# A change to a kernel

A Trainium2 kernel in raw Bass. Each change is traced through the code before it is run; then its result is given, and at the end why.

## The inputs

From the reference program:

~~~python
kernel_name = 'mk_decoder_postln_d1_seqx_r4_0a7646'
~~~

The reference program's inputs, by name, type and shape:

~~~text
x: float32 [2, 512, 256]
ctx_768: float32 [2, 1024, 192]
mask_BxS_bk0: bool [2, 512]
L0_attn_Wq: float32 [256, 256]
L0_attn_bq: float32 [256]
L0_attn_Wk: float32 [256, 256]
L0_attn_bk: float32 [256]
L0_attn_Wv: float32 [256, 256]
L0_attn_bv: float32 [256]
L0_attn_Wo: float32 [256, 256]
L0_attn_bo: float32 [256]
L0_xattn_Wq: float32 [256, 256]
L0_xattn_Wkv: float32 [512, 192]
L0_ffn_W_r: float32 [256, 256]
L0_ffn_W_k: float32 [256, 256]
L0_ffn_W_v: float32 [256, 256]
L0_ffn_mu_r: float32 [256]
L0_ffn_mu_k: float32 [256]
~~~

## The kernel

This version passes the check below. Parts that the changes do not touch are left out, as marked.

~~~python
from contextlib import ExitStack
import concourse.bass as bass
from concourse import mybir
F32 = mybir.dt.float32
BF16 = mybir.dt.bfloat16
I32 = mybir.dt.int32
U8 = mybir.dt.uint8
ALU = mybir.AluOpType
ACT = mybir.ActivationFunctionType
AX = mybir.AxisListType.X
P = 128
B, S, D = 2, 512, 256
H, HD = 16, 16
S2, DC = 1024, 192
CC = D // P
XC = 96
QT = S // P
KB = S // P
XKB = S2 // P
HG = 4
UNITS = H // HG
PAIRS = H // 2
VW = HD + 1
EPS = 1e-5
QSCALE = float(HD) ** -0.5
Q_PARTS = (0, 0, 0, 1, 1, 2)
K_PARTS = (2, 0, 1, 0, 1, 0)
SPLIT_ROWS = HD * len(Q_PARTS)
MAX_ROW = SPLIT_ROWS
MAX_ROWS = 2 * HG
CROSS_ROWS = SPLIT_ROWS + MAX_ROWS
SELF_ROWS = CROSS_ROWS + 3
PRING = 6
SELF_A = B * PAIRS
CROSS_A = B * UNITS
SELF_U = B * UNITS
LAST = QT - 1
def plan():
    at_step = list(range(SELF_A + UNITS)) + [None, None] + list(range(SELF_A + UNITS, SELF_A + CROSS_A))
    when = {a: s for s, a in enumerate(at_step) if a is not None}
    last_step = max(when.values()) + 3
    def proj(w, b, halves=1):
        return [("proj", w, b, dc, half) for dc in range(CC) for half in range(halves)]
    def two(kind, b):
        return [(kind, b, n) for n in range(2)]
    order = [("proj", "q", 0, 0, 0), ("proj", "k", 0, 0, 0)]
    xval = [[("xval", b, n) for n in range(XKB // 2)] for b in range(B)]
    split = (proj("q", 0) + proj("k", 0))[1::2] + proj("q", 1) + proj("k", 1) + proj("x", 0, 2) + proj("x", 1, 2)
    split[3], split[4] = split[4], split[3]
    beside = two("val", 0) + [None] + xval[0] + [("ctxsum", 0), ("mean", 0)] + two("val", 1) + [("ctxsum", 1)]
    early = {0: [split[0], beside[0], split[1]], 1: [split[2], beside[1]], 2: [split[3], beside[3]],
             3: [split[4], beside[4]], 4: [split[5], beside[5]], 5: [split[6], beside[6]],
             6: [split[7], ("ctxsum", 0), ("mean", 0)], 7: [split[8], ("val", 1, 0)], 8: [split[9], ("val", 1, 1)],
             9: [("ctxsum", 1), ("bias", 0), split[10]], 10: [split[11], ("bias", 1)], 11: [split[12]], 12: [split[13]]}
    first = when[SELF_A - 1] + 3
    placed = {
        first - 7: {1: two("attnT", 0), 5: two("wo", 0)},
        first - 6: {1: [("lnA", 1, 0)], 5: [("lnB", 1, 0)]},
        first - 5: {1: two("x1T", 0), 5: proj("c", 0), 7: [("qxread", 0)]},
        first - 4: {1: [("fill", 0)]},
        first + 1: {0: two("attnT", 1), 2: [xval[1][0]], 3: two("wo", 1), 5: [("lnA", 1, 1)], 6: [xval[1][1]]},
        first + 2: {0: [("lnB", 1, 1), xval[1][2]], 1: two("x1T", 1), 2: [xval[1][3]], 4: proj("c", 1),
                    5: [("qxread", 1)], 6: [("mean", 1)]},
        first + 3: {1: [("fill", 1)]},
        first + 4: {6: [("select", 0), ("rare", 0)], 7: [("lnA", 2, 0)]},
        first + 5: {2: [("lnB", 2, 0)], 4: two("x2T", 0), 5: [("mixA", 0)], 7: [("mixB", 0)]},
        first + 6: {1: two("fk", 0), 4: two("fr", 0), 7: [("fv", 0, 0)]},
        first + 7: {1: [("fv", 0, 1)], 2: [("lnA", 3, 0)], 6: [("lnB", 3, 0)]},
    }
    for s in range(last_step + 1):
        todo = early.get(s, [])
        for i in range(8):
            if s < len(at_step) and at_step[s] is not None:
                order.append(("A", at_step[s], i))
            a = next((a for a in when if when[a] == s - 2), None)
            if a is not None:
                order.append(("B", a, i))
            m = next((a for a in when if when[a] == s - 1), None)
            if i == 3 and m is not None:
                order.append(("M", m))
            if i in (1, 4, 6) and todo:
                order.append(todo.pop(0))
            order += placed.get(s, {}).get(i, [])
            if s >= 4 and s % 2 == 0 and (s - 4) // 2 < SELF_U and 2 <= i < 2 + KB:
                u = (s - 4) // 2
                order.append(("C", u, i - 2))
                if i == 1 + KB:
                    order += [("O", u)]
            if s >= 4 and s % 2 == 0 and (s - 4) // 2 < SELF_U and i == 6:
                order.append(("norm", (s - 4) // 2))
                if s == PAIRS + 2:
                    order.append(("kxread", 0))
            c = next((a for a in when if when[a] == s - 3 and a >= SELF_A), None)
            if c is not None:
                u = SELF_U + c - SELF_A
                if i < 4:
                    order += [("C", u, 2 * i), ("C", u, 2 * i + 1)]
                if i == 3:
                    order.append(("O", u))
                if i == 5:
                    order.append(("norm", u))
        if s == when[SELF_A - 1] + 2:
            order.append(("kxread", 1))
    b = B - 1
    order += [("select", b), ("rare", b), ("lnA", 2, b), ("lnB", 2, b)] + two("x2T", b) + [("mixA", b), ("mixB", b)]
    order += two("fk", b) + two("fr", b) + two("fv", b) + [("lnA", 3, b), ("lnB", 3, b)]
    return order
def decoder_layer(nc, x, xT, ctxT, mask, wqk, cols, wv, bv, wo, bo, xwqT, xwkvT, wrT, wkT, wvT, k_rows, q_rows, ident,
                  out):
    order = plan()
    items = [e for e in order if e[0] in ("proj", "val", "xval", "mean", "norm", "attnT", "wo", "x1T", "x2T", "fk",
                                          "fr", "fv")]
    nth = {e: n for n, e in enumerate(items)}
    ON_ACT = ("xval", "mean", "attnT", "x1T", "x2T", "fk", "fr")
    rank = {}
    for e in items:
        rank[e] = sum(1 for f in items[:nth[e] + 1] if (f[0] in ON_ACT) == (e[0] in ON_ACT))
    splits = [e for e in items if e[0] == "proj"]
    split_no = {e: k for k, e in enumerate(splits)}
    ln_no = {e[1:]: n + 1 for n, e in enumerate(e for e in order if e[0] == "lnA")}
    def fast(e):
        return e[1] == "c" or e in splits[:2]
    split_rank = {e: sum(1 for f in splits[:split_no[e] + 1] if fast(f) == fast(e)) for e in splits}
    ctx = ExitStack()
    with ctx:
        def sb(name, shape, dt=F32):
            return ctx.enter_context(nc.sbuf_tensor(name, shape, dt))
        def ps(name, shape, dt=F32):
            return ctx.enter_context(nc.psum_tensor(name, shape, dt))
        def sem(name):
            return ctx.enter_context(nc.semaphore(name))
        ops = [sb(f"ops{b}", [P, 2, H, S], BF16) for b in range(B)]
        kx = [ops[b][:, :, :, :].rearrange("p a h t -> p (a h t)").rearrange("p (h t) -> p h t", h=H) for b in range(B)]
        probs = sb("probs", [P, PRING * KB * S])
        pself = probs[:, :].rearrange("p (r k t) -> p r k t", r=PRING, k=KB)
        pcross = probs[:, :].rearrange("p (u j k t) -> p u j k t", u=3, j=HG, k=XKB)
        RARE = 2
        v_self = sb("v_self", [P, B * KB * H * VW])
        vs = v_self[:, :].rearrange("p (b k h d) -> p b k h d", b=B, k=KB, h=H)
        v_cross = sb("v_cross", [P, B, XKB, H, VW])
        x_sb = sb("x_sb", [P, B, QT, D])
        xT_sb = sb("xT_sb", [P, B, CC, S])
        ctx_sb = sb("ctx_sb", [P, 2, S2])
        attn = sb("attn", [P, B, QT, D])
        w_qk = sb("w_qk", [P, CC, 2 * D])
        w_v, w_o, w_xq = (sb(f"w{n}", [P, CC, D]) for n in ("v", "o", "xq"))
        w_kv = sb("w_kv", [XC, 2, 2 * D])
        qx0 = sb("qx0", [P, H, P], BF16)
        qx = [qx0[:, :, :], w_qk[:, :, :].rearrange("p c n -> p (c n)").bitcast(BF16).rearrange("p (h t) -> p h t", h=H)]
        q32 = sb("q32", [P, 2, S])
        parts = sb("parts", [P, 2, 3, S], BF16)
        outT = sb("outT", [P, S])
        identf = sb("identf", [P, P])
        identb = sb("identb", [P, P], BF16)
        cols_sb = sb("cols_sb", [P, 4, CC])
        bq_c, bk_c, mur_c, muk_c = (cols_sb[:, n, :] for n in range(4))
        bv_r, bo_r = sb("bv_r", [P, D]), sb("bo_r", [P, D])
        om_r, om_k = sb("om_r", [P, CC]), sb("om_k", [P, CC])
        meanv = sb("meanv", [P, B, D])
        csum = sb("csum", [XC, 2])
        csum_r = sb("csum_r", [XC, 2, P])
        mx = sb("mx", [P, 2, 8])
        mparts = sb("mparts", [P, 2, QT, HG, 2], BF16)
        rden = sb("rden", [P, QT, HG])
        stats = sb("stats", [P, QT, 6])
        mv = sb("mv", [P, QT, 2])
        ve = sb("ve", [P, QT])
        rstd = sb("rstd", [P, QT])
        nhalf = sb("nhalf", [P, QT])
        minus = sb("minus", [P, HG])
        mask_q = sb("mask_q", [P, B, QT], U8)
        mask_row = sb("mask_row", [1, B, QT, P], U8)
        live = sb("live", [1, B, QT])
        weight = sb("weight", [1, B, QT])
        behind = sb("behind", [1, B])
        count_i = sb("count_i", [1, B], I32)
        xm = sb("xm", [P, HG, 2])
        xmax = sb("xmax", [P, HG])
        xres = sb("xres", [P, HG])
        xparts = sb("xparts", [P, HG, 2], BF16)
        xrd = sb("xrd", [P, HG])
        cmax = sb("cmax", [P, HG])
# ... lines 183 to 188 left out
        def in_room(t):
            n = B * CC * t
            a = room[:, cursor[0]:cursor[0] + n].rearrange("p (b c t) -> p b c t", b=B, c=CC)
            cursor[0] += n
            return a
# ... lines 194 to 199 left out
        GROUPS = len(Q_PARTS)
        scr = {w: nc.dram_tensor(f"scr_{w}", [B, CC, GROUPS, HD, H // CC, S2 if w == "x" else S], BF16).ap()
# ... lines 202 to 206 left out
        INIT = 7
# ... lines 208 to 226 left out
        X = [{n: sem(f"x{n}{b}") for n in ("a_full", "a_max", "max2", "parts", "turned", "rows", "b_full", "exp", "c_done",
                                           "outT", "n_full", "n_done")} for b in range(B)]
        XTOT = {"a_full": 32, "a_max": 32, "parts": 12, "max2": 4, "turned": 4, "rows": 4, "b_full": 32, "exp": 32, "c_done": 4,
# ... lines 230 to 232 left out
        def bank(e):
            return psN[:, nth[e] % 2, :]
        def wait_emptied(eng, e):
            eng.wait_ge(act_emptied if e[0] in ON_ACT else dve_emptied, rank[e])
        def wait_split(eng, e):
            eng.wait_ge(dve_split if fast(e) else pool_split, split_rank[e])
        def wait_written(eng, k):
            eng.wait_ge(scr_written[k % 2], 16 * 3 * (k // 2 + 1))
        def cross(a):
            return (a - SELF_A) // UNITS, (a - SELF_A) % UNITS
        job = []
        for s in range(UNITS + 2):
            for i in range(8):
                if s < UNITS:
                    job.append(("A", s, i))
                if i < 4 and s >= 2:
                    job += [("C", s - 2, 2 * i), ("C", s - 2, 2 * i + 1)]
                if i == 3:
                    if s >= 2:
                        job += [("O", s - 2), ("norm", s - 2)]
                    if 1 <= s <= UNITS:
                        job.append(("M", s - 1))
                if i >= 4 and 1 <= s <= UNITS:
                    job.append(("B", s - 1, i - 4))
            if 1 <= s <= UNITS:
                job += [("B", s - 1, i) for i in range(4, 8)]
        def rare_tiles(eng, b, first=None):
            eng.wait_ge(count_ready, 1)
            count = eng.value_load(count_i[0:1, b:b + 1], min_val=0, max_val=QT - 1)
            with eng.If(count > 0):
                if first:
                    first()
                with eng.Fori(0, count) as n:
                    def at(name, c):
                        return n * XTOT[name] + c
                    eng.wait_ge(gate[b], n + 1)
                    eng.sem_inc(passed, 1)
                    yield (LAST - 1) - n, at
                if first:
                    eng.memset(gate_pad[:, :], 0.0).then_inc(rare_over[b], 1)
                eng.wait_ge(rare_over[b], 1)
        block = ctx.enter_context(nc.Block())
        @block.sync
        def _(sp):
            def load(dst, src, s):
                sp.dma_start(dst, src).then_inc(s, 16)
            def wide(w):
                return w.rearrange("(c p) n -> p c n", p=P)
            def stacked(w, b, dc):
                return scr[w][b, dc].rearrange("g d h t -> (g d) h t")
# ... lines 283 to 289 left out
            load(w_kv[:, :, :], xwkvT.rearrange("(c p) n -> p c n", p=XC), in_ctx)
            for e in order:
                if e[0] == "proj":
                    _, w, b, dc, half = e
                    k = split_no[e]
# ... lines 295 to 303 left out
                    if w == "k":
                        for op, split in ((0, k - 1), (1, k)):
                            wait_written(sp, split)
                            load(ops[b][0:SPLIT_ROWS, op, 8 * dc:8 * dc + 8, :], stacked("qk"[op], b, dc), rows_in[b][dc])
                elif e == ("ctxsum", 1):
                    sp.wait_ge(bank_full, nth[("mean", 0)] + 1)
                    sp.wait_ge(csum_ready, 1)
                    load(ctx_sb[0:XC, :, :], ctxT[1].rearrange("(c p) t -> p c t", p=XC), in_ctx)
                elif e[0] == "kxread":
                    b = e[1]
                    last = split_no[("proj", "x", b, CC - 1, 1)]
                    wait_written(sp, last)
                    wait_written(sp, last - 1)
                    sp.wait_ge(b_full, 8 * PAIRS * (b + 1))
                    for dc in range(CC):
                        load(kx[b][0:SPLIT_ROWS, 8 * dc:8 * dc + 8, :], stacked("x", b, dc), kx_in[b])
                        load(kx[b][MAX_ROW:CROSS_ROWS, :, dc * S:dc * S + S], k_rows[0:MAX_ROWS, :, :], kx_in[b])
                elif e[0] == "qxread":
                    b = e[1]
                    last = split_no[("proj", "c", b, CC - 1, 0)]
                    wait_written(sp, last)
                    wait_written(sp, last - 1)
                    for dc in range(CC):
                        load(qx[b][0:SPLIT_ROWS, 8 * dc:8 * dc + 8, :], stacked("c", b, dc)[:, :, LAST * P:S], qx_in[b])
                    if b == B - 1:
                        sp.wait_ge(c_done, SELF_U)
                        for dst, src in ((w_k2, wkT), (w_r, wrT), (w_v2, wvT)):
                            load(dst, wide(src), in_ffn)
                elif e[0] == "rare":
                    b = e[1]
                    for t, at in rare_tiles(sp, b):
                        for dc in range(CC):
                            load(qx[b][0:SPLIT_ROWS, 8 * dc:8 * dc + 8, :], stacked("c", b, dc)[:, :, bass.ts(t, P)],
                                 qx_in[b])
                elif e[0] == "lnB" and e[1] == 3:
                    sp.wait_ge(ln_done, ln_no[e[1:]])
                    load(out[e[2]].rearrange("(q p) d -> p q d", p=P), x_sb[:, e[2], :, :], stored)
            sp.wait_ge(stored, 16 * B)
        @block.gpsimd
        def _(pool):
            steps = [0]
            def step(ins):
                steps[0] += 1
                ins.then_inc(pool_step, 1)
                pool.wait_ge(pool_step, steps[0])
# ... lines 349 to 352 left out
            pool.memset(nhalf[:, :], -0.5).then_inc(init_done, 1)
            for e in order:
                if e[0] == "bias":
                    b = e[1]
                    pool.wait_ge(in_late, 16 * 5)
                    for q in range(QT):
                        ins = pool.tensor_tensor(x_sb[:, b, q, :], x_sb[:, b, q, :], bo_r[:, :], ALU.add)
                    ins.then_inc(residual, 1)
                elif e[0] == "proj" and not fast(e):
                    k = split_no[e]
                    pool.wait_ge(dve_emptied, rank[e])
# ... lines 364 to 369 left out
                    pool.tensor_tensor(pt[:, 2, :], v, pt[:, 1, :], ALU.subtract).then_inc(pool_split, 1)
                elif e[0] == "lnA":
                    pool.wait_ge(init_done, INIT)
                    pool.wait_ge(var_ready, ln_no[e[1:]])
# ... lines 374 to 392 left out
        def _(act):
# ... lines 394 to 403 left out
            act.dma_start(bo_r[:, :], bo.rearrange("(a n) -> a n", a=1).broadcast_to([P, D])).then_inc(in_late, 16)
            act.dma_start(w_o[:, :, :], wo.rearrange("(c p) n -> p c n", p=P)).then_inc(in_late, 16)
            act.dma_start(w_xq[:, :, :], xwqT.rearrange("(c p) n -> p c n", p=P)).then_inc(in_late, 16)
            act.wait_ge(in_ident, 16)
            act.activation(identb[:, :], identf[:, :], ACT.Copy).then_inc(init_done, 1)
            for e in order:
                kind = e[0]
                if kind == "B":
                    _, a, i = e
                    n = 8 * a + i
                    if a < SELF_A:
                        head = 2 * a + i // 4
                        if i % 4 == 0 and head >= PRING:
                            act.wait_ge(c_done, (head - PRING) // HG + 1)
                        dst = pself[:, head % PRING, i % 4, :]
                    else:
                        u = a - SELF_A + SELF_U
                        if i == 0:
                            act.wait_ge(c_done, u - 1)
# ... lines 423 to 426 left out
                elif kind == "M":
                    a = e[1]
                    act.wait_ge(max_turned, a + 1)
                    if a < SELF_A:
                        b, h = a // PAIRS, 2 * (a % PAIRS)
                        act.activation(ops[b][MAX_ROW:CROSS_ROWS, 0, h:h + 2, :],
                                       psT[0:MAX_ROWS, a % 2, :].unsqueeze(1).broadcast_to([MAX_ROWS, 2, S]), ACT.Copy)\
# ... lines 434 to 439 left out
                elif kind == "O":
                    u = e[1]
                    act.wait_ge(c_done, u + 1)
                    if u >= 1:
                        act.wait_ge(bank_full, nth[("norm", u - 1)] + 1)
                    w = S if u < SELF_U else P
                    act.activation(outT[:, 0:w], psC[:, 0:w], ACT.Copy).then_inc(outT_ready, 1)
                elif kind in ON_ACT:
                    act.wait_ge(bank_full, nth[e] + 1)
                    bk_ = bank(e)
                    if kind == "xval":
                        _, b, i = e
                        for j in range(2):
                            ins = act.activation(v_cross[:, b, 2 * i + j, :, 0:HD],
                                                 bk_[:, j * D:j * D + D].rearrange("p (h d) -> p h d", h=H), ACT.Copy)
                    elif kind == "mean":
                        ins = act.activation(meanv[:, e[1], :], bk_[:, 0:D], ACT.Copy)
                    elif kind == "x2T":
                        ins = act.activation(x2T[:, e[1], e[2], 1:S + 1], bk_, ACT.Copy)
                    elif kind == "fr":
                        ins = act.activation(attn[:, e[1], 2 * e[2]:2 * e[2] + 2, :].rearrange("p q d -> p (q d)"), bk_,
                                             ACT.Tanh, scale=0.5)
                    else:
                        ins = act.activation(xT_sb[:, e[1], e[2], :], bk_, ACT.Relu if kind == "fk" else ACT.Copy)
                    ins.then_inc(act_emptied, 1)
                elif kind == "fill":
                    b = e[1]
                    act.wait_ge(bank_full, nth[("attnT", b, CC - 1)] + 1)
                    wait_emptied(act, ("mean", b))
                    act.activation(attn[:, b, :, :], meanv[:, b, :].unsqueeze(1).broadcast_to([P, QT, D]), ACT.Copy)\
                       .then_inc(filled, 1)
                elif kind == "mixA":
                    b = e[1]
                    wait_emptied(act, ("x2T", b, CC - 1))
                    act.wait_ge(om_ready, 2)
                    act.wait_ge(pad_ready, 1)
                    for om, mixed in ((om_k, xk), (om_r, xr)):
                        for cc in range(CC):
                            act.activation(mixed[:, b, cc, :], x2T[:, b, cc, 0:S], ACT.Copy, scale=om[:, cc:cc + 1])\
                               .then_inc(mix_prev, 1)
                elif kind == "rare":
                    b = e[1]
                    for t, at in rare_tiles(act, b):
                        for f in job:
                            if f[0] == "B":
                                _, g, i = f
                                act.wait_ge(X[b]["b_full"], at("b_full", 8 * g + i + 1))
                                if g >= 1 and i == 0:
                                    act.wait_ge(X[b]["c_done"], at("c_done", g))
                                act.activation(pcross[:, RARE, i // 2, 4 * (i % 2):4 * (i % 2) + 4, :]
                                               .rearrange("p k t -> p (k t)"), psB[:, i % 2, :], ACT.Exp)\
                                   .then_inc(X[b]["exp"], 1)
                            elif f[0] == "M":
                                g = f[1]
                                act.wait_ge(X[b]["turned"], at("turned", g + 1))
                                act.activation(qx[b][MAX_ROW:CROSS_ROWS, HG * g:HG * g + HG, :],
                                               psT[0:MAX_ROWS, 0, 0:P].unsqueeze(1).broadcast_to([MAX_ROWS, HG, P]),
                                               ACT.Copy).then_inc(X[b]["rows"], 1)
                            elif f[0] == "O":
                                g = f[1]
                                act.wait_ge(X[b]["c_done"], at("c_done", g + 1))
                                if g >= 1:
                                    act.wait_ge(X[b]["n_full"], at("n_full", g))
                                act.activation(outT[:, 0:P], psC[:, 0:P], ACT.Copy).then_inc(X[b]["outT"], 1)
        @block.vector
        def _(dve):
            steps = [0]
            def step(ins):
                steps[0] += 1
                ins.then_inc(dve_step, 1)
                dve.wait_ge(dve_step, steps[0])
            dve.memset(psC[:, :], 0.0).then_inc(init_done, 1)
            for at_e, e in enumerate(order):
                kind = e[0]
                if e == ("A", 0, 0):
                    for q in range(QT):
                        ins = dve.memset(weight[0:1, :, q:q + 1], float(QT - 1 - q))
                    dve.wait_ge(in_mask, 32)
                    step(dve.tensor_reduce(live[0:1, :, :], mask_row[0:1, :, :, :], AX, ALU.max))
                    step(dve.tensor_tensor(live[0:1, :, :], live[0:1, :, :], weight[0:1, :, :], ALU.mult))
                    step(dve.tensor_reduce(behind[0:1, :], live[0:1, :, :], AX, ALU.max))
                    dve.tensor_scalar(count_i[0:1, :], behind[0:1, :], 0.0, None, ALU.add).then_inc(count_ready, 1)
                    dve.wait_ge(in_qk, 16 * 3)
                    dve.tensor_scalar(om_r[:, :], mur_c, -1.0, 1.0, ALU.mult, ALU.add).then_inc(om_ready, 1)
                    dve.tensor_scalar(om_k[:, :], muk_c, -1.0, 1.0, ALU.mult, ALU.add).then_inc(om_ready, 1)
                if kind == "A":
                    _, a, i = e
                    n = 8 * a + i
                    if i == 0 and a >= 2:
                        dve.wait_ge(max_parts, a - 1)
                    dve.wait_ge(a_full, n + 1)
                    dve.tensor_reduce(mx[:, a % 2, i:i + 1], psA[:, n % 2, :], AX, ALU.max).then_inc(a_max, 1)
                elif kind == "M":
                    a = e[1]
                    m = mx[:, a % 2, :].rearrange("p (j q) -> p j q", j=2 if a < SELF_A else HG)
                    dve.wait_ge(a_max, 8 * (a + 1))
                    if a < 2:
                        dve.wait_ge(init_done, INIT)
                    else:
                        dve.wait_ge(max_turned, a - 1)
                    if a < SELF_A:
                        j = 2 * (a % 2)
                        o = [mparts[:, a % 2, :, j:j + 2, part].rearrange("p q j -> p j q") for part in range(2)]
                    else:
                        dve.wait_ge(max_parts, a)
                        step(dve.tensor_reduce(cmax[:, :], m, AX, ALU.max))
                        m = cmax[:, :]
                        o = [mparts[:, a % 2, 0, :, part] for part in range(2)]
                    step(dve.tensor_scalar(o[0], m, -1.0, None, ALU.mult))
                    dve.scalar_tensor_tensor(out=o[1], in0=m, scalar=-1.0, in1=o[0], op0=ALU.mult, op1=ALU.subtract)\
                       .then_inc(max_parts, 1)
                elif kind == "ctxsum":
                    b = e[1]
                    dve.wait_ge(in_ctx, 16 * (2 + b))
                    step(dve.tensor_reduce(csum[:, :], ctx_sb[0:XC, :, :], AX, ALU.add))
                    if b:
                        dve.wait_ge(bank_full, nth[("mean", 0)] + 1)
                    dve.tensor_scalar(csum_r[:, :, :], csum[:, :].unsqueeze(2).broadcast_to([XC, 2, P]), 1.0 / S2,
                                      None, ALU.mult).then_inc(csum_ready, 1)
                elif kind == "fk":
                    wait_emptied(dve, e)
                    act_ = xT_sb[:, e[1], e[2], :]
                    dve.tensor_tensor(act_, act_, act_, ALU.mult).then_inc(squared, 1)
                elif kind in ("proj", "val", "norm", "wo", "fv"):
                    dve.wait_ge(bank_full, nth[e] + 1)
                    bk_ = bank(e)
                    if kind == "proj":
                        _, w, b, dc, half = e
                        k = split_no[e]
                        if k >= 2:
                            wait_split(dve, splits[k - 2])
                        v, pt = q32[:, k % 2, :], parts[:, k % 2, :, :]
                        if w == "q":
                            ins = dve.tensor_scalar(v, bk_, bq_c[:, dc:dc + 1], QSCALE, ALU.add, ALU.mult)
                        elif w == "k":
                            ins = dve.tensor_scalar(v, bk_, bk_c[:, dc:dc + 1], None, ALU.add)
                        else:
                            ins = dve.tensor_scalar(v, bk_, QSCALE if w == "c" else 1.0, None, ALU.mult)
                        ins.then_inc(dve_emptied, 1)
                        if fast(e):
                            dve.wait_ge(dve_emptied, rank[e])
                            if k >= 2:
                                wait_written(dve, k - 2)
                            step(dve.tensor_copy(pt[:, 0, :], v))
                            step(dve.tensor_tensor(v, v, pt[:, 0, :], ALU.subtract))
                            step(dve.tensor_copy(pt[:, 1, :], v))
                            dve.tensor_tensor(pt[:, 2, :], v, pt[:, 1, :], ALU.subtract).then_inc(dve_split, 1)
                    elif kind == "val":
                        _, b, half = e
                        dve.wait_ge(in_v, 16 * 3)
                        for j in range(2):
                            ins = dve.tensor_tensor(vs[:, b, 2 * half + j, :, 0:HD],
                                                    bk_[:, j * D:j * D + D].rearrange("p (h d) -> p h d", h=H),
                                                    bv_r[:, :].rearrange("p (h d) -> p h d", h=H), ALU.add)
                        ins.then_inc(dve_emptied, 1)
                    elif kind == "norm":
                        u = e[1]
                        tiles = QT if u < SELF_U else 1
                        b, g = u % SELF_U // UNITS, u % UNITS
                        turned = bk_.rearrange("p (q j c) -> p q j c", q=QT, j=HG)
                        if u:
                            wait_emptied(dve, ("norm", u - 1))
                        step(dve.reciprocal(rden[:, 0:tiles, :], turned[:, 0:tiles, :, HD]))
                        for q in range(tiles):
                            dst = attn[:, b, q, :] if u < SELF_U else tile_att[:, b, :]
                            ins = dve.tensor_tensor(
                                dst[:, 64 * g:64 * g + 64].rearrange("p (j d) -> p j d", j=HG),
                                turned[:, q, :, 0:HD], rden[:, q, :].unsqueeze(2).broadcast_to([P, HG, HD]), ALU.mult)
                        ins.then_inc(dve_emptied, 1)
                    elif kind == "wo":
                        _, b, half = e
                        dve.wait_ge(residual, b + 1)
                        r = x_sb[:, b, 2 * half:2 * half + 2, :].rearrange("p q d -> p (q d)")
                        dve.tensor_tensor(r, bk_, r, ALU.add).then_inc(dve_emptied, 1)
                    else:
# ... lines 615 to 621 left out
                        step(dve.scalar_tensor_tensor(out=r, in0=sl, scalar=0.5, in1=r, op0=ALU.mult, op1=ALU.add))
                elif kind == "lnA":
                    _, which, b = e
                    n = ln_no[e[1:]]
                    if which == 1:
                        wait_emptied(dve, ("wo", b, 1))
                    if which == 2:
                        dve.wait_ge(filled, b + 1)
# ... lines 630 to 637 left out
                    step(ins)
                    dve.tensor_scalar(ve[:, :], mv[:, :, 1], EPS, None, ALU.add).then_inc(var_ready, 1)
                elif kind == "lnB":
                    _, which, b = e
                    n = ln_no[e[1:]]
# ... lines 643 to 647 left out
                elif kind == "select":
                    b = e[1]
                    dve.wait_ge(filled, b + 1)
                    wait_emptied(dve, ("norm", SELF_U + UNITS * b + UNITS - 1))
                    step(dve.copy_predicated(attn[:, b, LAST, :], mask_q[:, b, LAST:QT].broadcast_to([P, D]),
                                             tile_att[:, b, :]))
# ... lines 654 to 662 left out
                elif kind == "rare":
                    b = e[1]
                    def settle():
                        done = order[:at_e]
                        def count(k):
                            return sum(1 for f in done if f[0] == k)
                        for s, n in ((a_max, count("A")), (exp_done, count("B")), (max_rows, count("M")),
                                     (outT_ready, count("O")), (c_done, count("O")), (filled, b + 1),
                                     (act_emptied, sum(1 for f in done if f[0] in ON_ACT)),
                                     (dve_emptied, sum(1 for f in done if f in nth and f[0] not in ON_ACT))):
                            dve.wait_ge(s, n)
                        dve.memset(gate_pad[:, :], 0.0).then_inc(gate[b], 1)
                    for t, at in rare_tiles(dve, b, settle):
                        for f in job:
                            if f[0] == "A":
                                _, g, i = f
                                if i == 0 and g >= 1:
                                    dve.wait_ge(X[b]["max2"], at("max2", g))
                                dve.wait_ge(X[b]["a_full"], at("a_full", 8 * g + i + 1))
                                dve.tensor_reduce(xm[:, i // 2, i % 2:i % 2 + 1], psA[:, i % 2, :], AX, ALU.max)\
                                   .then_inc(X[b]["a_max"], 1)
                                if i == 7:
# ... lines 685 to 687 left out
                                    dve.tensor_reduce(xmax[:, :], xm[:, :, :], AX, ALU.max).then_inc(X[b]["max2"], 1)
                            elif f[0] == "norm":
                                g = f[1]
                                dve.wait_ge(X[b]["n_full"], at("n_full", g + 1))
# ... lines 692 to 714 left out
        def _(pe):
            def project(e, terms):
                bk_ = bank(e)
                for c0, c1, pairs in terms:
                    for n, (l, r) in enumerate(pairs):
                        ins = pe.matmul(bk_[:, c0:c1], l, r, start=(n == 0), stop=(n == len(pairs) - 1))
                ins.then_inc(bank_full, 1)
            def by_tile(e, source, w):
                half = e[2]
                project(e, [(j * D, j * D + D, [(source(c, slice((2 * half + j) * P, (2 * half + j + 1) * P)), w[:, c, :])
                                                for c in range(CC)]) for j in range(2)])
            def turn(e, sources):
                bk_ = bank(e)
                for q, src in enumerate(sources):
                    ins = pe.transpose(bk_[:, q * P:q * P + P], src, identf[:, :])
                ins.then_inc(bank_full, 1)
            for e in order:
                kind = e[0]
                if e in nth and nth[e] >= 2:
                    wait_emptied(pe, items[nth[e] - 2])
                if kind == "proj":
                    _, w, b, dc, half = e
                    if w == "x":
# ... lines 738 to 741 left out
                    if w == "c":
                        pe.wait_ge(in_late, 16 * 5)
                        wait_emptied(pe, ("x1T", b, CC - 1))
                        wt = w_xq[:, :, :]
                    else:
# ... lines 747 to 750 left out
                    project(e, [(0, S, [(wt[:, c, dc * P:dc * P + P], xT_sb[:, b, c, :]) for c in range(CC)])])
                elif kind == "val":
                    pe.wait_ge(in_v, 16 * 3)
                    by_tile(e, lambda c, t: xT_sb[:, e[1], c, t], w_v)
                elif kind == "xval":
                    _, b, i = e
                    pe.wait_ge(in_ctx, 16 * (2 + b))
                    project(e, [(j * D, j * D + D, [(ctx_sb[0:XC, c, (2 * i + j) * P:(2 * i + j + 1) * P],
                                                     w_kv[:, c, D:2 * D]) for c in range(2)]) for j in range(2)])
                elif kind == "mean":
                    pe.wait_ge(csum_ready, e[1] + 1)
                    project(e, [(0, D, [(csum_r[:, c, :], w_kv[:, c, D:2 * D]) for c in range(2)])])
                elif kind == "norm":
                    u = e[1]
                    pe.wait_ge(outT_ready, u + 1)
                    turn(e, [outT[:, q * P:q * P + P] for q in range(QT if u < SELF_U else 1)])
                elif kind == "attnT":
                    _, b, dc = e
                    wait_emptied(pe, ("norm", UNITS * b + UNITS - 1))
                    turn(e, [attn[:, b, q, dc * P:dc * P + P] for q in range(QT)])
                elif kind == "wo":
                    pe.wait_ge(in_late, 16 * 5)
                    wait_emptied(pe, ("attnT", e[1], CC - 1))
                    by_tile(e, lambda c, t: xT_sb[:, e[1], c, t], w_o)
                elif kind in ("x1T", "x2T"):
                    _, b, dc = e
                    pe.wait_ge(ln_done, ln_no[(1 if kind == "x1T" else 2, b)])
                    turn(e, [x_sb[:, b, q, dc * P:dc * P + P] for q in range(QT)])
                elif kind == "fk":
# ... lines 780 to 789 left out
                elif kind == "A":
# ... lines 791 to 794 left out
                    if a < SELF_A:
                        b, h, q = a // PAIRS, 2 * (a % PAIRS) + i // 4, i % 4
                        if i == 0 and a % 4 == 0:
                            pe.wait_ge(rows_in[b][(a % PAIRS) // 4], 16 * 2)
                            pe.wait_ge(in_const[b], 16 * 2)
                        rows, keys = ops[b][0:SELF_ROWS, 0, h, q * P:q * P + P], ops[b][0:SELF_ROWS, 1, h, :]
                    else:
                        b, g = cross(a)
                        h, half = HG * g + i // 2, i % 2
                        if i == 0 and g == 0:
                            pe.wait_ge(kx_in[b], 16 * 2 * CC)
                            pe.wait_ge(qx_in[b], 16 * CC)
# ... lines 807 to 818 left out
                elif kind == "B":
# ... lines 820 to 825 left out
                    if a < SELF_A:
                        b, h, kb = a // PAIRS, 2 * (a % PAIRS) + i // 4, i % 4
                        ins = pe.matmul(psB[:, n % 2, :], ops[b][0:SELF_ROWS, 1, h, kb * P:kb * P + P],
                                        ops[b][0:SELF_ROWS, 0, h, :], start=True, stop=True)
# ... lines 830 to 837 left out
                elif kind == "C":
                    _, u, kb = e
                    b, g = u % SELF_U // UNITS, u % UNITS
                    if kb == 0:
                        pe.wait_ge(exp_done, 16 * (u + 1) if u < SELF_U else 8 * (u - SELF_U + SELF_A + 1))
                        pe.wait_ge(init_done, INIT)
                        if u:
                            pe.wait_ge(outT_ready, u)
                        if g == 0:
                            wait_emptied(pe, ("val", b, 1) if u < SELF_U else ("xval", b, XKB // 2 - 1))
                    blocks = KB if u < SELF_U else XKB
                    for j in range(HG):
                        if u < SELF_U:
                            vals, exps, w = vs[:, b, kb, HG * g + j, :], pself[:, (HG * u + j) % PRING, kb, :], S
                        else:
# ... lines 853 to 857 left out
                elif kind == "rare":
                    b = e[1]
                    for t, at in rare_tiles(pe, b):
                        for f in job:
                            if f[0] == "A":
                                _, g, i = f
                                if g == 0 and i == 0:
                                    pe.wait_ge(qx_in[b], at("qx", 16 * 2 * CC))
                                if 8 * g + i >= 2:
# ... lines 867 to 891 left out
                            elif f[0] == "C":
# ... lines 893 to 900 left out
                                if kb == XKB - 1:
                                    ins.then_inc(X[b]["c_done"], 1)
                            elif f[0] == "norm":
                                g = f[1]
                                pe.wait_ge(X[b]["outT"], at("outT", g + 1))
# ... lines 906 to 909 left out
def kernel(**inputs):
# ... lines 911 to 914 left out
    def arr(name):
        return np.asarray(inputs[name])
    def by_head(b):
        return np.ascontiguousarray(b.reshape(CC, H // CC, HD).transpose(2, 1, 0).reshape(P, CC))
    def columns(w):
        return np.ascontiguousarray(w.reshape(-1, CC, H // CC, HD).transpose(0, 1, 3, 2).reshape(-1, D))
    def T(a):
        return np.ascontiguousarray(np.swapaxes(a, -1, -2))
    slopes = (np.float32(1) / np.float32(2) ** (np.arange(H, dtype=np.float32) / np.float32(H))).astype(np.float32)
    term = slopes[:, None] * np.arange(S, dtype=np.float32)[None, :]
    hi = term.astype(ml_dtypes.bfloat16)
    mid = (term - hi.astype(np.float32)).astype(ml_dtypes.bfloat16)
    low = (term - hi.astype(np.float32) - mid.astype(np.float32)).astype(ml_dtypes.bfloat16)
    one = np.ones_like(hi)
    mine = [one * (np.arange(H) % HG == r // 2).astype(ml_dtypes.bfloat16)[:, None] for r in range(MAX_ROWS)]
    k_rows = np.stack(mine + [hi, mid, low])
    q_rows = np.stack([0 * one] * MAX_ROWS + [one, one, one])
    kvT = T(arr("L0_xattn_Wkv"))
    data = {
        "x": arr("x"), "xT": T(arr("x")), "ctxT": T(arr("ctx_768")), "mask": arr("mask_BxS_bk0"),
        "w_qk": np.concatenate([columns(arr("L0_attn_Wq")), columns(arr("L0_attn_Wk"))], axis=1),
        "cols": np.concatenate([by_head(arr("L0_attn_bq")), by_head(arr("L0_attn_bk")), T(arr("L0_ffn_mu_r").reshape(CC, P)),
                                T(arr("L0_ffn_mu_k").reshape(CC, P))], axis=1), "wv": arr("L0_attn_Wv"), "bv": arr("L0_attn_bv"), "wo": arr("L0_attn_Wo"),
        "bo": arr("L0_attn_bo"), "xwqT": columns(T(arr("L0_xattn_Wq"))), "xwkvT": np.concatenate([columns(kvT[:, :D]), kvT[:, D:]], axis=1),
        "wrT": T(arr("L0_ffn_W_r")), "wkT": T(arr("L0_ffn_W_k")), "wvT": T(arr("L0_ffn_W_v")),
# ... lines 940 to 943 left out
    for name, a in data.items():
        a = np.ascontiguousarray(a)
        arrays[f"in_{name}"] = a
        args.append(nc.dram_tensor(f"in_{name}", a.shape, mybir.dt.from_np(a.dtype), kind="ExternalInput").ap())
    args.append(nc.dram_tensor("out_x", (B, S, D), F32, kind="ExternalOutput").ap())
# ... lines 949 to 951 left out
~~~

## The check

Each version is built for the chip and then run in the instruction-level simulator with its race detector on. The run must end, and the outputs must be finite and agree with the reference within bounds. A version can fail by a data race, a semaphore race, a deadlock, NaN or inf, wrong values, a read of memory that it has not written, or a refusal by the build. The simulator fills memory that was never written with NaN and refuses most reads of bytes that still belong to an earlier tile.

## Change 1, to the kernel above

~~~diff
--- before.py
+++ after.py
@@ -35,6 +35,7 @@
 CROSS_A = B * UNITS
 SELF_U = B * UNITS
 LAST = QT - 1
+M_AT = 2
 def plan():
     at_step = list(range(SELF_A + UNITS)) + [None, None] + list(range(SELF_A + UNITS, SELF_A + CROSS_A))
     when = {a: s for s, a in enumerate(at_step) if a is not None}
@@ -43,24 +44,26 @@
         return [("proj", w, b, dc, half) for dc in range(CC) for half in range(halves)]
     def two(kind, b):
         return [(kind, b, n) for n in range(2)]
-    order = [("proj", "q", 0, 0, 0), ("proj", "k", 0, 0, 0)]
     xval = [[("xval", b, n) for n in range(XKB // 2)] for b in range(B)]
-    split = (proj("q", 0) + proj("k", 0))[1::2] + proj("q", 1) + proj("k", 1) + proj("x", 0, 2) + proj("x", 1, 2)
-    split[3], split[4] = split[4], split[3]
-    beside = two("val", 0) + [None] + xval[0] + [("ctxsum", 0), ("mean", 0)] + two("val", 1) + [("ctxsum", 1)]
-    early = {0: [split[0], beside[0], split[1]], 1: [split[2], beside[1]], 2: [split[3], beside[3]],
-             3: [split[4], beside[4]], 4: [split[5], beside[5]], 5: [split[6], beside[6]],
-             6: [split[7], ("ctxsum", 0), ("mean", 0)], 7: [split[8], ("val", 1, 0)], 8: [split[9], ("val", 1, 1)],
-             9: [("ctxsum", 1), ("bias", 0), split[10]], 10: [split[11], ("bias", 1)], 11: [split[12]], 12: [split[13]]}
+    q, k, px = ([proj(w, b, n) for b in range(B)] for w, n in (("q", 1), ("k", 1), ("x", 2)))
+    order = [q[0][0], k[0][0], q[0][1]] + two("val", 0) + xval[0] + [k[0][1]]
     first = when[SELF_A - 1] + 3
     placed = {
+        1: {2: [q[1][0]], 6: [k[1][0]]},
+        2: {1: [("bias", 0), ("bias", 1)], 5: [q[1][1]]},
+        3: {2: [k[1][1]], 6: [px[0][0]]},
+        5: {2: [px[0][1]], 6: [px[0][2]]},
+        7: {2: [px[0][3]], 4: [("ctxsum", 0)], 5: [("val", 1, 0)], 7: [("mean", 0)]},
+        8: {3: [("ctxsum", 1)]},
+        9: {2: [("val", 1, 1)], 4: [px[1][0]], 6: [xval[1][0]]},
         first - 7: {1: two("attnT", 0), 5: two("wo", 0)},
-        first - 6: {1: [("lnA", 1, 0)], 5: [("lnB", 1, 0)]},
+        first - 6: {1: [("lnA", 1, 0)], 5: [("lnB", 1, 0), px[1][1]]},
         first - 5: {1: two("x1T", 0), 5: proj("c", 0), 7: [("qxread", 0)]},
-        first - 4: {1: [("fill", 0)]},
-        first + 1: {0: two("attnT", 1), 2: [xval[1][0]], 3: two("wo", 1), 5: [("lnA", 1, 1)], 6: [xval[1][1]]},
-        first + 2: {0: [("lnB", 1, 1), xval[1][2]], 1: two("x1T", 1), 2: [xval[1][3]], 4: proj("c", 1),
-                    5: [("qxread", 1)], 6: [("mean", 1)]},
+        first - 4: {1: [("fill", 0)], 5: [px[1][2]]},
+        first - 3: {2: [px[1][3]], 4: [xval[1][1]], 6: [xval[1][2]]},
+        first - 1: {2: [xval[1][3]], 6: [("mean", 1)]},
+        first + 1: {0: two("attnT", 1), 3: two("wo", 1), 5: [("lnA", 1, 1)]},
+        first + 2: {0: [("lnB", 1, 1)], 1: two("x1T", 1), 4: proj("c", 1), 5: [("qxread", 1)]},
         first + 3: {1: [("fill", 1)]},
         first + 4: {6: [("select", 0), ("rare", 0)], 7: [("lnA", 2, 0)]},
         first + 5: {2: [("lnB", 2, 0)], 4: two("x2T", 0), 5: [("mixA", 0)], 7: [("mixB", 0)]},
@@ -68,28 +71,25 @@
         first + 7: {1: [("fv", 0, 1)], 2: [("lnA", 3, 0)], 6: [("lnB", 3, 0)]},
     }
     for s in range(last_step + 1):
-        todo = early.get(s, [])
+        m = next((a for a in when if when[a] == s - 1), None)
+        if m is not None:
+            order.append(("chain", m))
         for i in range(8):
             if s < len(at_step) and at_step[s] is not None:
                 order.append(("A", at_step[s], i))
             a = next((a for a in when if when[a] == s - 2), None)
             if a is not None:
                 order.append(("B", a, i))
-            m = next((a for a in when if when[a] == s - 1), None)
-            if i == 3 and m is not None:
+            if i == M_AT and m is not None:
                 order.append(("M", m))
-            if i in (1, 4, 6) and todo:
-                order.append(todo.pop(0))
+            u, odd = (s - 4) // 2, (s - 4) % 2
+            if 0 <= u < SELF_U and odd and i == 0:
+                order.append(("norm", u))
             order += placed.get(s, {}).get(i, [])
-            if s >= 4 and s % 2 == 0 and (s - 4) // 2 < SELF_U and 2 <= i < 2 + KB:
-                u = (s - 4) // 2
-                order.append(("C", u, i - 2))
-                if i == 1 + KB:
-                    order += [("O", u)]
-            if s >= 4 and s % 2 == 0 and (s - 4) // 2 < SELF_U and i == 6:
-                order.append(("norm", (s - 4) // 2))
-                if s == PAIRS + 2:
-                    order.append(("kxread", 0))
+            if 0 <= u < SELF_U and not odd and i % 2 == 0:
+                order.append(("C", u, i // 2))
+                if i == 6:
+                    order.append(("O", u))
             c = next((a for a in when if when[a] == s - 3 and a >= SELF_A), None)
             if c is not None:
                 u = SELF_U + c - SELF_A
@@ -99,6 +99,8 @@
                     order.append(("O", u))
                 if i == 5:
                     order.append(("norm", u))
+        if s == PAIRS + 2:
+            order.append(("kxread", 0))
         if s == when[SELF_A - 1] + 2:
             order.append(("kxread", 1))
     b = B - 1
@@ -529,7 +531,7 @@
                         dve.wait_ge(max_parts, a - 1)
                     dve.wait_ge(a_full, n + 1)
                     dve.tensor_reduce(mx[:, a % 2, i:i + 1], psA[:, n % 2, :], AX, ALU.max).then_inc(a_max, 1)
-                elif kind == "M":
+                elif kind == "chain":
                     a = e[1]
                     m = mx[:, a % 2, :].rearrange("p (j q) -> p j q", j=2 if a < SELF_A else HG)
                     dve.wait_ge(a_max, 8 * (a + 1))
~~~

### Trace

1. Hunks in order.
   - `M_AT = 2` is a constant.
   - In `plan()`, the opening list now holds q00, k00, q01, `val` 0, four `xval` 0 and k01. `early` is gone. `placed` has new positions for q/k/x projections, `val` 1, `xval` 1, `ctxsum`, `mean` and `bias`. This touches psN banks (`nth[e] % 2`), q32, parts, ctx_sb, csum and the emptied, split and written semaphores.
   - In the step loop, a new `("chain", m)` opens each step and `M` moves from i=3 to i=2. Self `C` goes to i=0,2,4,6 with `O` at 6. Self `norm` goes to i=0 of the next odd step. `kxread` 0 moves to the end of step 10.
   - In the vector block, the max arithmetic runs under `"chain"` rather than `"M"`. It touches mx, mparts, cmax, max_parts and max_turned.

2. Constants: SELF_A=16, UNITS=4, CROSS_A=8, SELF_U=8. `when[a]=a` up to 19, then 20..23 sit at steps 22..25. So `first`=18 and last_step=28. The new keys 1,2,3,5,7,8,9 and 11,12,13,14,15,17,19,20,21 and up are distinct, so no dict entry is lost. Is every item still present once? q and k have four each, x has four per batch (px[1] at 9, 12, 14, 15), and `xval` 1 is at 9, 15, 15, 17. `mean` is at 7 and 17, `ctxsum` at 7 and 8, and both `bias` at 2. Nothing is missing or doubled. For s<4 `u` is negative, and `0 <= u` guards it.

3. SP pairs splits by position: `for op, split in ((0, k - 1), (1, k))`. Does each k projection still follow its own q? Split numbers are q00 0, k00 1, q01 2, k01 3, q10 4, k10 5, q11 6, k11 7. Values between them are not `proj`, so each pair matches. `fast` still picks `splits[:2]` = q00, k00.

4. Later splits are px0 8..11, px1_0 12, px1_1 13, c0 14 and 15, px1_2 16, px1_3 17, c1 18 and 19. Now c0 falls inside px1. `qxread` 0 waits on 15 and 14, which are exactly the c0 pair. `kxread` 1 (end of step 17) waits on 17 and 16, and those totals are 48*9 on each parity, which take in 12 and 13. `kxread` 0 waits on 11 and 10. Could split 12, already issued on the same parity as 10, fill that count early? A DMA count that a later transfer in flight can help fill is unsafe, as the Trainium skill's DMA page warns. The vector path closes it with `wait_written(dve, k - 2)`; the Pool path's equivalent is in lines 364 to 369, left out. In the old order px1_0 likewise preceded `kxread` 0, so that dependence is not new.

5. q32 reuse with mixed engines: DVE does `wait_split(dve, splits[k - 2])` before writing. For c00 (14) it waits on Pool's 12; for px1_2 (16) it waits on DVE's own split 14; for c10 (18) it waits on Pool's 16. `split_rank` counts within its own class in order, so each wait names the right increment.

6. ctx_sb: SP reloads it at `ctxsum` 1 after `bank_full` reaches `nth[("mean", 0)] + 1` and `csum_ready` 1. Do all batch-0 readers come before? `xval` 0 is in the opening, px0_3 is at step 7 i=2, and `mean` 0 is at step 7 i=7. PE matmuls complete in program order, so that bank_full value covers them. The DVE reader raised csum_ready. `ctxsum` 1 on DVE waits in_ctx 48; its supplier needs only PE's `mean` 0, which needs csum_ready 1 from step 7. There is no cycle. `xval` 1 waits `16 * (2 + b)`.

7. Chain, first trip: a=0 at step 1 before `A` 1. It waits a_max 8, then init_done 7 from code ahead of the loops. PE's `M` 0 at i=2 follows. Middle, a=10 at step 11: it waits max_turned 9, meaning `M` 8 on PE, at step 9. Last, a=23 at step 26: max_turned 22 is `M` 21 at step 24.
   mx reuse: `A` a needs max_parts a-1, meaning chain a-2, which is earlier. cmax reuse: `dve.wait_ge(max_parts, a)` precedes its write. mparts is guarded by max_turned. ACT's `M` still waits max_turned a+1, so its ops rows are written after the maxima of those heads. `B` a comes at step `when[a]`+2; its printed part does not show the max_rows wait (820 to 825 are left out), but `M` precedes it in the order.

8. Moving self `C`: does exp ever wait on a later `C`? ACT `B` with head 6 (a=3, step 5) needs c_done 1, and `C` 0 ends at step 4 i=6. Head 10 (a=5, step 7) needs 2, and `C` 1 ends at step 6. Head 30 (a=15, step 17) needs 7, and `C` 6 ends at step 16. Cross a=16 (step 18) needs 7; a=17 (step 19) needs 8, and `C` 7 ends at step 18. For input, `C` 7 needs exp_done 128, which ends at step 17. All suppliers are earlier.

9. Moving self `norm`: `O` u at step 2u+4 i=6 needs bank_full of `norm` u-1, placed at step 2u+3. `O` 8 (step 19 i=3) needs `norm` 7 at step 19 i=0. Does `attnT` 1, also at step 19 i=0, come before `norm` 7? The norm append stands above `order += placed...`, so no. `attnT` 0 is at step 11 i=1 and `norm` 3 at step 11 i=0. Both hold, and outT keeps its guard.

10. Remaining moves. `bias` at step 2 waits `in_late` 80; three of its loads are visibly issued by ACT before its loop, the others are left out. `wo` 0 comes later. Rows for `A` 8 come from k10 (step 1), and rows for `A` 12 from k11 (step 3). xT_sb[1] is last read by `val` 1 at step 9, and `attnT` 1 overwrites it only after bank_full at step 19. `kxread` 0 waits b_full 64, met by step 9; cross `A` 16 at step 16 follows both reads. `C` 4 at step 12 needs `val` 1, done at step 9. `fill` 1 (step 21) follows `mean` 1 (step 17). psN's rule `items[nth[e] - 2]` adapts to any order.

11. `rare` 0 at step 22 i=6: `settle` counts `A`, `B`, `M`, `O` from the same list. No chain opens step 22, as no `when` equals 21, and chain 20 runs at step 23. Max counts match `M` 0..19.

12. Weighing: each traced wait has its supplier earlier in the common order, and each reused buffer keeps a count that adapts to it. The riskiest new access is c0's use of q32 and parts between px1 splits, closed on the printed side by `wait_split(dve, splits[k - 2])` and `wait_written(dve, k - 2)`. Some Pool, SP and PE lines are left out. The forecast is that it passes.

Verdict before the run: it passes the check (chance of passing: 86 in 100).

### Result

The version passed the check.

## Why change 1 passed

A near version deadlocked:

~~~text
DeadlockException: Deadlock detected!
simulate(): machine quiescent with 20 timeline(s) still parked — deadlock:
  core 0 I-1012: parked on SemWait { wait: SyncWait { sync_type: semaphore, id: 110, ant_name: Some("bank_full"), wait_mode: sem_ge_imm, wait_value: Some(46), wait_reg: None }, receive_overhead_ns: 8 }
  core 0 I-170: parked on SemWait { wait: SyncWait { sync_type: semaphore, id: 113, ant_name: Some("dve_split"), wait_mode: sem_ge_imm, wait_value: Some(5), wait_reg: None }, receive_overhead_ns: 0 }
[cut]
~~~

From that version to this one:

~~~diff
--- before.py
+++ after.py
@@ -83,12 +83,12 @@
             if i == M_AT and m is not None:
                 order.append(("M", m))
+            u, odd = (s - 4) // 2, (s - 4) % 2
+            if 0 <= u < SELF_U and odd and i == 0:
+                order.append(("norm", u))
             order += placed.get(s, {}).get(i, [])
-            u, odd = (s - 4) // 2, (s - 4) % 2
             if 0 <= u < SELF_U and not odd and i % 2 == 0:
                 order.append(("C", u, i // 2))
                 if i == 6:
                     order.append(("O", u))
-            if 0 <= u < SELF_U and odd and i == 0:
-                order.append(("norm", u))
             c = next((a for a in when if when[a] == s - 3 and a >= SELF_A), None)
             if c is not None:
~~~

The place most likely to break is step 19, i=0, where `("norm", 7)` and `19: {0: two("attnT", 1), ...}` (the `first + 1` entry, `first` = 18) meet. On PE, `attnT` of batch 1 starts with `wait_emptied(pe, ("norm", UNITS * b + UNITS - 1))`, which is norm 7. That count rises only after PE has itself issued norm 7's transposes. PE follows `order`, so norm 7 must come first. `order.append(("norm", u))` now stands above `order += placed.get(s, {}).get(i, [])`, so it does. Batch 0 needed no such care: norm 3 is at step 11, i=0, and its `attnT` at i=1.

The near version appended the norm after `placed`. PE then met `attnT` 1 first and waited on work behind it in its own queue. Recounting `items` in that order puts mean 1 at 44, the first `attnT` 1 at 45 and norm 7 at 47. The parked `bank_full` wait of 46 is thus that of `attnT` 1, likely on ACT. The `dve_split` wait of 5 fits the fifth fast split, the first `c` of batch 1, which lies behind the stall; its waiter's line is left out. The rule comes from the code; the message confirms the place.

On a chip. No chip run of this version is shown, and a pass in the simulator leaves that open.

The trace in hindsight. Step 9 decided it: it asked whether `attnT` 1 precedes `norm` 7 at step 19, i=0, and closed that with the append standing above `placed`, the very line that separates the two versions. Its counts recompute: c_done 7 and 8, exp_done 128, max_turned 9 and 22, and the split numbers 0 to 19. Step 4's doubt about split 12 filling a count early rested on left-out Pool lines; `wait_written(dve, k - 2)` covers only fast splits, and 12 is not one. Steps 7 and 10 also leaned on left-out lines, for the `max_rows` wait and the remaining `in_late` loads. The pass settles these for the simulator only.

To carry over. When a change moves entries in one order list that every engine follows, check each entry whose wait needs another entry's result on the same engine, and confirm the supplier is appended first even where both land in the same step and slot.
